# A change to a kernel

A Trainium2 kernel in raw Bass. Each change is traced through the code before it is run; then its result is given, and at the end why.

## The inputs

From the reference program:

~~~python
kernel_name = 'mk_lm_tower_d1_tok_ids256_r4_0626ef'
~~~

The reference program's inputs, by name, type and shape:

~~~text
x: int32 [8, 256]
L0_tok_emb: float32 [50257, 64]
L0_tok_W: float32 [64, 64, 9]
L0_tok_b: float32 [64]
L0_attn_W_ih_0: float32 [256, 64]
L0_attn_W_hh_0: float32 [256, 256]
L0_attn_b_ih_0: float32 [256]
L0_attn_b_hh_0: float32 [256]
L0_attn_W_ih_1: float32 [256, 256]
L0_attn_W_hh_1: float32 [256, 256]
L0_attn_b_ih_1: float32 [256]
L0_attn_b_hh_1: float32 [256]
L0_attn_fc_w: float32 [64, 256]
L0_attn_fc_b: float32 [64]
L0_ffn_router_w: float32 [8, 64]
L0_ffn_w1: float32 [8, 64, 64]
L0_ffn_b1: float32 [8, 64]
L0_ffn_w2: float32 [8, 64, 64]
L0_ffn_b2: float32 [8, 64]
~~~

## The kernel

This version passes the check below. Lines that stand in the diff are not repeated here, as marked.

~~~python
import concourse.bass as bass
from concourse import mybir
from contextlib import ExitStack
F32 = mybir.dt.float32
BF16 = mybir.dt.bfloat16
I32 = mybir.dt.int32
U32 = mybir.dt.uint32
ALU = mybir.AluOpType
ACT = mybir.ActivationFunctionType
AX = mybir.AxisListType
BATCH, TIME = 8, 256
VOCAB, D, TAPS = 50257, 64, 9
HID = 256
EXPERTS = 8
HALO = TAPS // 2
PAD = 2 * HALO
STEPS = 16
# ... lines 18 to 24 stand in the diff
FT = (WIN + 127) // 128
PAIRS = EXPERTS // 2
EPS = 1e-5
def hi(ap):
    return ap.bitcast(BF16)[..., 1::2]
def build(nc, ids, table, conv_w, conv_b, wih0, whh0, bih0, bhh0, wih1, whh1, bih1, bhh1,
          fc_w, fc_b, router, w1, b1, w2, b2, ident, sel, expert_no, out):
    out_v = out.rearrange("b t d -> t b d")
    with ExitStack() as ctx:
        def sb(name, shape, dt=F32):
            return ctx.enter_context(nc.sbuf_tensor(name, shape, dt))
        def bank(name):
            return ctx.enter_context(nc.psum_tensor(name, [128, 512], F32))
# ... lines 38 to 45 stand in the diff
        conv_sb = sb("conv_sb", [128, FT, D])
        fc_sb = sb("fc_sb", [128, KT, D])
        conv_bias = sb("conv_bias", [D, 1])
        fc_bias = sb("fc_bias", [D, 1])
        router_sb = sb("router_sb", [D, EXPERTS])
        w1_sb = sb("w1_sb", [D + 1, EXPERTS * D])
        w2_sb = sb("w2_sb", [128, PAIRS, D])
        b2_sb = sb("b2_sb", [EXPERTS, D])
        id_sb = sb("id_sb", [128, 128])
        sel_f = sb("sel_f", [PARTS * EXPERTS, PAIRS * 128])
        sel_sb = sb("sel_sb", [PARTS * EXPERTS, PAIRS * 128], BF16)
        eno_sb = sb("eno_sb", [128, EXPERTS])
        ones = sb("ones", [1, SUB * BATCH], BF16)
        half_neg = sb("half_neg", [128, 1])
        warm = sb("warm", [1, 1])
        ids_sb = sb("ids_sb", [TOK, TILES], I32)
        start_f = sb("start_f", [TOK, TILES])
        start_row = sb("start_row", [TOK, TILES], U32)
        row_now = sb("row_now", [TOK, 1], U32)
        window = sb("window", [TOK, WIN])
        winT = sb("winT", [128, FT, TOK])
        convT = sb("convT", [D, TOK])
        h_now = sb("h_now", [TOK, D])
        h_all = sb("h_all", [TOK, TILES * D])
# ... lines 70 to 76 stand in the diff
        h2 = sb("h2", [TOK, D])
        xn2 = sb("xn2", [TOK, D + 1])
        x2T = sb("x2T", [D + 1, TOK])
        hx = sb("hx", [TOK, D])
# ... lines 81 to 87 stand in the diff
        c1 = sb("c1", [TOK, EXPERTS])
        c2 = sb("c2", [TOK, EXPERTS])
        comb = sb("comb", [TOK, PARTS, EXPERTS])
        combT = sb("combT", [PARTS * EXPERTS, TOK])
        act = sb("act", [128, PAIRS, TOK])
        actc = sb("actc", [128, PAIRS, TOK])
        yT = sb("yT", [D, TOK])
        o_sb = sb("o_sb", [TOK, D])
        pre = [[bank(f"pre{l}{j}") for j in range(2)] for l in range(2)]
        bank_t, bank_a, bank_f, bank_u = bank("bank_t"), bank("bank_a"), bank("bank_f"), bank("bank_u")
        pre_v = [[p[:, 0:KT * SUB * 24].rearrange("p (m s c) -> p m s c", m=KT, s=SUB) for p in pl] for pl in pre]
        winT_ps = bank_t[:, :].rearrange("p (f t) -> p f t", t=TOK)
        cb_ps = winT_ps
        win4_ps, convT_ps = bank_a[0:64, 0:128], bank_a[0:D, 128:256]
        h_ps, xT_ps = bank_a[:, 256:256 + D], bank_a[0:D + 1, 320:448]
        fcT_ps, h2_ps, x2T_ps = bank_f[0:D, 0:128], bank_f[:, 128:128 + D], bank_f[0:D + 1, 192:320]
        logit_ps, combT_ps = bank_f[:, 320:328], bank_f[0:24, 336:464]
        u_ps = bank_u[:, :].rearrange("p (e t) -> p e t", t=TOK)
        yT_ps, y_ps = bank_u[0:D, 0:128], bank_u[:, 128:128 + D]
        ld_ids, ld_rnn0, ld_rnn1, ld_conv, ld_moe, ld_misc, ld_bias = (
            sem(n) for n in ("ld_ids", "ld_rnn0", "ld_rnn1", "ld_conv", "ld_moe", "ld_misc", "ld_bias"))
        init_done, split0, split1, split_own, moe_ready, starts_ready = (
            sem(n) for n in ("init_done", "split0", "split1", "split_own", "moe_ready", "starts_ready"))
        prod_done = [sem("prod_done0"), sem("prod_done1")]
        sum_done = [sem("sum_done0"), sem("sum_done1")]
        tanh_done = [sem("tanh_done0"), sem("tanh_done1")]
# ... lines 114 to 127 stand in the diff
        block = ctx.enter_context(nc.Block())
        FULL = dict(gather=True, l0=True, l1_old=True, l1_new=True, a=True, f1=True, f2=True)
        def only(**k):
            return {**dict.fromkeys(FULL, False), **k}
        FIRST = [(-1, only(a=True, gather=True)), (0, only(l0=True, l1_new=True, a=True, gather=True)),
                 (1, {**FULL, "f2": False}), (2, FULL)]
        LAST = [(TILES - 2, {**FULL, "gather": False}), (TILES - 1, {**FULL, "a": False, "gather": False}), (TILES, only(l1_old=True, f1=True, f2=True)),
                (TILES + 1, only(f2=True))]
        LOOP = (3, TILES - 2)
        def periods(eng, body):
            for i, has in FIRST:
                body(i, has)
            with eng.Fori(*LOOP) as i:
                body(i, FULL)
            for i, has in LAST:
                body(i, has)
        def reach(eng, semaphore, value):
            if isinstance(value, int) and value <= 0:
# ... lines 146 to 151 stand in the diff
        def l1_here(has, s):
            return has["l1_old"] if s < LAG else has["l1_new"]
        @block.sync
# ... lines 155 to 166 stand in the diff
            sp.dma_start(bias1[0:1, 0, :], bih1).then_inc(ld_rnn1, 16)
            sp.dma_start(b1_tmp[:], bhh1).then_inc(ld_rnn1, 16)
            sp.dma_start(w1_sb[0:D, :], w1).then_inc(ld_moe, 16)
            sp.dma_start(w1_sb[D:D + 1, :], b1).then_inc(ld_moe, 16)
            sp.dma_start(w2_sb[:], w2.rearrange("(g p) d -> p g d", p=128)).then_inc(ld_moe, 16)
            sp.dma_start(b2_sb[:], b2).then_inc(ld_moe, 16)
            sp.dma_start(router_sb[:], router).then_inc(ld_moe, 16)
            sp.dma_start(sel_f[:], sel).then_inc(ld_moe, 16)
            sp.dma_start(eno_sb[:], expert_no).then_inc(ld_moe, 16)
            def store(t):
                sp.wait_ge(o_done, t + 1)
                sp.dma_start(out_v[bass.ds(t * STEPS, STEPS), :, :], o_sb[:]).then_inc(stored, 16)
            with sp.Fori(0, TILES) as t:
                store(t)
            sp.wait_ge(stored, 16 * TILES)
        @block.gpsimd
        def _(pool):
            nc.gpsimd.memset(half_neg[:], -0.5).then_inc(init_done, 1)
            nc.gpsimd.memset(xn[:, D:D + 1], 1.0).then_inc(init_done, 1)
            nc.gpsimd.memset(xn2[:, D:D + 1], 1.0).then_inc(init_done, 1)
            pool.wait_ge(init_done, 6)
            pool.wait_ge(starts_ready, 1)
            def gather(t):
                reach(pool, win_t, t)
                reach(pool, gathered, 16 * t)
                nc.gpsimd.tensor_copy(row_now[:], start_row[:, bass.ds(t, 1)])
                pool.drain()
                pool.indirect_dma_start(out=window[:, :], out_offset=None, in_=table,
                                        in_offset=bass.IndirectOffsetOnAxis(ap=row_now[:, 0:1], axis=0)
# ... lines 196 to 203 stand in the diff
                    reach(pool, rw_done, t)
                    nc.gpsimd.tensor_tensor(gap[:, 0:1], top[:, 0:1], top[:, 1:2], ALU.subtract)
                    nc.gpsimd.tensor_tensor(gap[:, 1:2], top[:, 1:2], top[:, 0:1], ALU.subtract).then_inc(gap_done, 1)
                    waits_apart(pool, (topi_done, t + 1), (rw_done, t + 1))
                    nc.gpsimd.tensor_scalar(share[:], rw[:], 0.5, 0.5, ALU.mult, ALU.add).then_inc(share_done, 1)
                    waits_apart(pool, (share_done, t + 1))
                    nc.gpsimd.tensor_scalar(c1[:], eno_sb[:], top_f[:, 0:1], share[:, 0:1], ALU.is_equal, ALU.mult)
                    nc.gpsimd.tensor_scalar(c2[:], eno_sb[:], top_f[:, 1:2], share[:, 1:2], ALU.is_equal, ALU.mult).then_inc(c12, 1)
# ... lines 212 to 217 stand in the diff
                    nc.gpsimd.tensor_copy(h_all[:, bass.ds(t * D, D)], h_now[:]).then_inc(h_saved, 1)
                    waits_apart(pool, (st1, t + 1))
                    nc.gpsimd.tensor_scalar(ve1[:], mv1[:, 1:2], EPS, None, ALU.add).then_inc(var1, 1)
                    pool.wait_ge(var1, t + 1)
                    nc.gpsimd.tensor_tensor(rs1[:], ve1[:], half_neg[:], ALU.pow).then_inc(rs1_done, 1)
                    waits_apart(pool, (xT_t, t), (rs1_done, t + 1))
                    nc.gpsimd.tensor_scalar(xn[:, 0:D], h_now[:], mv1[:, 0:1], rs1[:], ALU.subtract, ALU.mult).then_inc(xn_done, 1)
                if has["f1"]:
                    t = i - 1
                    waits_apart(pool, (st2, t + 1))
                    nc.gpsimd.tensor_scalar(ve2[:], mv2[:, 1:2], EPS, None, ALU.add).then_inc(var2, 1)
                    pool.wait_ge(var2, t + 1)
                    nc.gpsimd.tensor_tensor(rs2[:], ve2[:], half_neg[:], ALU.pow).then_inc(rs2_done, 1)
                    waits_apart(pool, (x2T_t, t), (rs2_done, t + 1))
                    nc.gpsimd.tensor_scalar(xn2[:, 0:D], h2[:], mv2[:, 0:1], rs2[:], ALU.subtract, ALU.mult).then_inc(xn2_done, 1)
                    pool.wait_ge(xn2_done, t + 1)
                    reach(pool, o_done, t)
                    nc.gpsimd.tensor_tensor(hx[:], h2[:], xn2[:, 0:D], ALU.add).then_inc(hx_done, 1)
            periods(pool, body)
        @block.scalar
        def _(ac):
            ac.dma_start(conv_sb[:, 0:FT - 1, :], conv_w[0:(FT - 1) * 128, :].rearrange("(f p) d -> p f d", p=128)).then_inc(ld_conv, 16)
            ac.dma_start(conv_sb[0:WIN - (FT - 1) * 128, FT - 1, :], conv_w[(FT - 1) * 128:WIN, :]).then_inc(ld_conv, 16)
            ac.dma_start(fc_sb[:], fc_w.rearrange("(k p) d -> p k d", p=128)).then_inc(ld_conv, 16)
            ac.dma_start(conv_bias[:], conv_b).then_inc(ld_misc, 16)
            ac.dma_start(fc_bias[:], fc_b).then_inc(ld_misc, 16)
            ac.wait_ge(init_done, 6)
            nc.scalar.activation(warm[:], half_neg[0:1, :], ACT.Gelu)
            ac.wait_ge(ld_misc, 32)
            def tanh(l, i, s, slot):
                ac.wait_ge(sum_done[l], 16 * i + (s + 1 - LAG * l))
                nc.scalar.activation(hid[l][:, slot, :, 0, :], z[l][:], ACT.Tanh).then_inc(tanh_done[l], 1)
            def filler(i, has, s, b):
# ... lines 251 to 295 stand in the diff
                for s in range(STEPS):
                    if has["l0"]:
                        tanh(0, i, s, s)
                    filler(i, has, s, 0)
                    if l1_here(has, s):
                        tanh(1, i, s, (s - LAG) % STEPS)
                    filler(i, has, s, 1)
            periods(ac, body)
        @block.vector
        def _(dve):
            for l in range(2):
                nc.vector.memset(hid[l][:, STEPS - 1], 0.0).then_inc(init_done, 1)
            nc.vector.memset(ones[:], 1.0).then_inc(init_done, 1)
            dve.wait_ge(ld_ids, 16)
            nc.vector.tensor_scalar(start_f[:], ids_sb[:], float(-HALO), float(VOCAB - 1 + HALO), ALU.max, ALU.min).then_inc(split_own, 1)
            dve.wait_ge(split_own, 1)
            nc.vector.tensor_scalar(start_row[:], start_f[:], float(PAD - HALO), None, ALU.add).then_inc(starts_ready, 1)
            own = [1]
            def split(w, done):
                for p in (1, 2):
                    ins = nc.vector.tensor_tensor(w[:, p, :], w[:, p - 1, :], hi(w[:, p - 1, :]), ALU.subtract)
                    if p == 1:
                        own[0] += 1
                        ins.then_inc(split_own, 1)
# ... lines 320 to 329 stand in the diff
                dve.wait_ge(ld_rnn1, 64)
                nc.vector.tensor_tensor(bias1[:, 0, :], bias1[:, 0, :], b1_tmp[:], ALU.add).then_inc(split_own, 1)
# ... lines 332 to 338 stand in the diff
            def count(l, i, s):
                return 16 * i + (s + 1 - LAG * l)
            def add_groups(l, i, s, slot):
                dve.wait_ge(prod_done[l], count(l, i, s))
# ... lines 343 to 412 stand in the diff
                        nc.vector.tensor_tensor(o_sb[:], y_ps, hx[:], ALU.add).then_inc(o_done, 1)
            def body(i, has):
                for s in range(STEPS):
# ... lines 416 to 429 stand in the diff
        @block.tensor
        def _(pe):
            mm = nc.tensor.matmul
            pe.wait_ge(init_done, 6)
            pe.wait_ge(ld_conv, 64)
            def recurrent(l, i, s, slot):
                reach(pe, state_ready[l], 16 * i + (s - LAG * l))
                prev = (slot - 1) % STEPS
                for k in range(KT):
                    moving = hi(hid[l][:, prev, k].rearrange("p c b -> p (c b)"))
                    for m in range(KT):
                        for p in range(PARTS):
                            w = hi(whh_sb[l][:, p, k * HID + m * 128:k * HID + m * 128 + 128])
                            last = mm(pre_v[l][slot // SUB][:, m, slot % SUB, :], w, moving,
# ... lines 444 to 463 stand in the diff
                              hid[1][:, j * SUB:(j + 1) * SUB, k, 0, :],
# ... lines 465 to 559 stand in the diff
                for s in range(STEPS):
                    if has["l0"]:
                        recurrent(0, i, s, s)
                    filler(i, has, s, 0)
                    if l1_here(has, s):
                        recurrent(1, i, s, (s - LAG) % STEPS)
                    filler(i, has, s, 1)
            periods(pe, body)
_NAMES = ["ids", "table", "conv_w", "conv_b", "wih0", "whh0", "bih0", "bhh0", "wih1", "whh1", "bih1", "bhh1",
          "fc_w", "fc_b", "router", "w1", "b1", "w2", "b2", "ident", "sel", "expert_no"]
def kernel(**inputs):
    import numpy as np
    import concourse.bacc as bacc
    from concourse.bass_utils import run_bass_kernel_spmd
    v = {k: np.asarray(a) for k, a in inputs.items()}
    emb = v["L0_tok_emb"]
    selector = np.zeros((PARTS, EXPERTS, PAIRS, 2, D), np.float32)
    for e in range(EXPERTS):
        selector[:, e, e // 2, e % 2, :] = 1.0
    a = {
        "ids": v["x"].T.reshape(TILES, TOK).T,
        "table": np.concatenate([np.repeat(emb[:1], PAD, 0), emb, np.repeat(emb[-1:], PAD, 0)]),
        "conv_w": v["L0_tok_W"].transpose(2, 1, 0).reshape(WIN, D),
        "conv_b": v["L0_tok_b"].reshape(D, 1),
        "wih0": v["L0_attn_W_ih_0"].T, "whh0": v["L0_attn_W_hh_0"].T,
        "bih0": v["L0_attn_b_ih_0"].reshape(1, HID), "bhh0": v["L0_attn_b_hh_0"].reshape(1, HID),
        "wih1": v["L0_attn_W_ih_1"].T, "whh1": v["L0_attn_W_hh_1"].T,
        "bih1": v["L0_attn_b_ih_1"].reshape(1, HID), "bhh1": v["L0_attn_b_hh_1"].reshape(1, HID),
        "fc_w": v["L0_attn_fc_w"].T, "fc_b": v["L0_attn_fc_b"].reshape(D, 1),
        "router": v["L0_ffn_router_w"].T,
        "w1": v["L0_ffn_w1"].transpose(1, 0, 2).reshape(D, EXPERTS * D), "b1": v["L0_ffn_b1"].reshape(1, EXPERTS * D),
        "w2": v["L0_ffn_w2"].reshape(EXPERTS * D, D), "b2": v["L0_ffn_b2"],
        "ident": np.eye(128, dtype=np.float32),
        "sel": selector.reshape(PARTS * EXPERTS, PAIRS * 128),
        "expert_no": np.tile(np.arange(EXPERTS, dtype=np.float32), (TOK, 1)),
    }
    nc = bacc.Bacc("TRN2", target_bir_lowering=False, num_devices=1)
    arrays, args = {}, []
    for name in _NAMES:
        x = np.ascontiguousarray(a[name])
        arrays[f"in_{name}"] = x
        args.append(nc.dram_tensor(f"in_{name}", x.shape, mybir.dt.from_np(x.dtype), kind="ExternalInput").ap())
    out = nc.dram_tensor("out", (BATCH, TIME, D), F32, kind="ExternalOutput").ap()
    build(nc, *args, out)
    r = run_bass_kernel_spmd(nc, [arrays], core_ids=[0])
    return r.results[0]["out"]
~~~

## The check

Each version is built for the chip and then run in the instruction-level simulator with its race detector on. The run must end, and the outputs must be finite and agree with the reference within bounds. A version can fail by a data race, a semaphore race, a deadlock, NaN or inf, wrong values, a read of memory that it has not written, or a refusal by the build. The simulator fills memory that was never written with NaN and refuses most reads of bytes that still belong to an earlier tile.

## Change 1, to the kernel above

~~~diff
--- before.py
+++ after.py
@@ -18,7 +18,7 @@
 TOK = STEPS * BATCH
 TILES = TIME // STEPS
 SUB = 8
-LAG = SUB + 1
+LAG = SUB + 2
 PARTS = 3
 KT = HID // 128
 WIN = TAPS * D
@@ -38,8 +38,8 @@
         def sem(name):
             return ctx.enter_context(nc.semaphore(name))
         whh_sb = [sb(f"whh{l}", [128, PARTS, KT * HID]) for l in range(2)]
-        wih1_sb = sb("wih1_sb", [128, PARTS, KT * HID])
-        wih0_sb = sb("wih0_sb", [D + 1, PARTS, HID])
+        wih1_sb = sb("wih1_sb", [128, KT * HID])
+        wih0_sb = sb("wih0_sb", [D + 1, HID])
         bias1 = sb("bias1", [1, PARTS, HID])
         b_tmp = sb("b_tmp", [D + 1, HID])
         b1_tmp = sb("b1_tmp", [1, HID])
@@ -70,7 +70,7 @@
         stats1, mv1, ve1, rs1 = sb("stats1", [TOK, 6]), sb("mv1", [TOK, 2]), sb("ve1", [TOK, 1]), sb("rs1", [TOK, 1])
         stats2, mv2, ve2, rs2 = sb("stats2", [TOK, 6]), sb("mv2", [TOK, 2]), sb("ve2", [TOK, 1]), sb("rs2", [TOK, 1])
         xn = sb("xn", [TOK, D + 1])
-        xT = sb("xT", [D + 1, STEPS, PARTS, BATCH])
+        xT = sb("xT", [D + 1, STEPS * BATCH])
         hid = [sb(f"hid{l}", [128, STEPS, KT, PARTS, BATCH]) for l in range(2)]
         z = [sb(f"z{l}", [128, KT, BATCH]) for l in range(2)]
         fcT = sb("fcT", [D, TOK])
@@ -81,7 +81,6 @@
         top = sb("top", [TOK, 8])
         top_i = sb("top_i", [TOK, 8], U32)
         top_f = sb("top_f", [TOK, 2])
-        logit = sb("logit", [TOK, EXPERTS])
         gap = sb("gap", [TOK, 2])
         rw = sb("rw", [TOK, 2])
         share = sb("share", [TOK, 2])
@@ -114,14 +113,14 @@
         rest_done = [sem("rest_done0"), sem("rest_done1")]
         state_ready = [sem("state_ready0"), sem("state_ready1")]
         (gathered, win_t, win_sb, conv_done, conv_sb_done, h_t, h_sb, st1a, st1, var1, rs1_done, xn_done,
-         xT_t, xT_sb, xT_rest, xT_done) = (sem(n) for n in (
+         xT_t, xT_sb) = (sem(n) for n in (
              "gathered", "win_t", "win_sb", "conv_done", "conv_sb_done", "h_t", "h_sb", "st1a", "st1", "var1",
-             "rs1_done", "xn_done", "xT_t", "xT_sb", "xT_rest", "xT_done"))
+             "rs1_done", "xn_done", "xT_t", "xT_sb"))
         (fc_done, fc_sb_done, h2_t, h2_done, st2a, st2, var2, rs2_done, xn2_done, x2T_t, x2T_sb, logit_done, hx_done,
-         logit_sb, top_done, topi_done, gap_done, rw_done, c12, comb_hi, comb_rest, comb_done, combT_t, combT_sb,
+         top_done, topi_done, gap_done, rw_done, c12, comb_hi, comb_rest, comb_done, combT_t, combT_sb,
          u_done, cb_done, index_done, act_done, actc_done, y_done, yT_sb, y_t, o_done, stored) = (sem(n) for n in (
              "fc_done", "fc_sb_done", "h2_t", "h2_done", "st2a", "st2", "var2", "rs2_done", "xn2_done", "x2T_t", "x2T_sb",
-             "logit_done", "hx_done", "logit_sb", "top_done", "topi_done", "gap_done", "rw_done", "c12", "comb_hi",
+             "logit_done", "hx_done", "top_done", "topi_done", "gap_done", "rw_done", "c12", "comb_hi",
              "comb_rest", "comb_done", "combT_t", "combT_sb", "u_done", "cb_done", "index_done", "act_done", "actc_done",
              "y_done", "yT_sb", "y_t", "o_done", "stored"))
         h_saved, share_done = sem("h_saved"), sem("share_done")
@@ -146,6 +145,7 @@
                 return
             eng.wait_ge(semaphore, value)
         def waits_apart(eng, *waits):
+            waits = [(semaphore, v if isinstance(v, int) else eng.to_reg(v)) for semaphore, v in waits]
             eng.wait_ge(init_done, 6)
             for semaphore, value in waits:
                 reach(eng, semaphore, value)
@@ -155,12 +155,12 @@
         def _(sp):
             sp.dma_start(ids_sb[:], ids).then_inc(ld_ids, 16)
             sp.dma_start(id_sb[:], ident).then_inc(ld_conv, 16)
-            sp.dma_start(wih0_sb[0:D, 0, :], wih0).then_inc(ld_bias, 16)
-            sp.dma_start(wih0_sb[D:D + 1, 0, :], bih0).then_inc(ld_bias, 16)
+            sp.dma_start(wih0_sb[0:D, :], wih0).then_inc(ld_bias, 16)
+            sp.dma_start(wih0_sb[D:D + 1, :], bih0).then_inc(ld_bias, 16)
             sp.dma_start(b_tmp[D:D + 1, :], bhh0).then_inc(ld_bias, 16)
             sp.dma_start(whh_sb[0][:, 0, :].rearrange("p (k m) -> p k m", k=KT),
                          whh0.rearrange("(k p) m -> p k m", p=128)).then_inc(ld_rnn0, 16)
-            sp.dma_start(wih1_sb[:, 0, :].rearrange("p (k m) -> p k m", k=KT),
+            sp.dma_start(wih1_sb[:].rearrange("p (k m) -> p k m", k=KT),
                          wih1.rearrange("(k p) m -> p k m", p=128)).then_inc(ld_rnn1, 16)
             sp.dma_start(whh_sb[1][:, 0, :].rearrange("p (k m) -> p k m", k=KT),
                          whh1.rearrange("(k p) m -> p k m", p=128)).then_inc(ld_rnn1, 16)
@@ -196,8 +196,6 @@
                                         ).then_inc(gathered, 16)
             gather(0)
             def body(i, has):
-                if has["gather"]:
-                    gather(i + 2)
                 if has["f2"]:
                     t = i - 2
                     pool.wait_ge(top_done, t + 1)
@@ -212,6 +210,8 @@
                     pool.wait_ge(c12, t + 1)
                     reach(pool, combT_t, t)
                     nc.gpsimd.tensor_tensor(comb[:, 0, :], c1[:], c2[:], ALU.add).then_inc(comb_hi, 1)
+                if has["gather"]:
+                    gather(i + 2)
                 if has["a"]:
                     t = i + 1
                     pool.wait_ge(h_sb, t + 1)
@@ -251,45 +251,46 @@
                 at = (s, b)
                 if has["a"]:
                     t = i + 1
-                    if at in ((2, 0), (2, 1)):
-                        k = 2 * b
+                    if at == (4, 1):
                         ac.wait_ge(win_t, t + 1)
-                        nc.scalar.copy(winT[:, k:k + 2, :], winT_ps[:, k:k + 2, :]).then_inc(win_sb, 1)
-                    if at == (3, 0):
+                        nc.scalar.copy(winT[:, 0:2, :], winT_ps[:, 0:2, :]).then_inc(win_sb, 1)
+                    if at == (5, 0):
+                        nc.scalar.copy(winT[:, 2:4, :], winT_ps[:, 2:4, :]).then_inc(win_sb, 1)
+                    if at == (5, 1):
                         nc.scalar.copy(winT[0:64, 4, :], win4_ps).then_inc(win_sb, 1)
-                    if at == (8, 1):
+                    if at == (7, 0):
                         ac.wait_ge(conv_done, t + 1)
                         nc.scalar.activation(convT[:], convT_ps, ACT.Identity, bias=conv_bias[:]).then_inc(conv_sb_done, 1)
-                    if at == (9, 1):
+                    if at == (8, 0):
                         ac.wait_ge(h_t, t + 1)
                         reach(ac, xn_done, t)
                         nc.scalar.copy(h_now[:], h_ps).then_inc(h_sb, 1)
                     if at == (12, 1):
                         ac.wait_ge(xT_t, t + 1)
-                        nc.scalar.copy(xT[:, :, 0, :], xT_ps.rearrange("p (s b) -> p s b", b=BATCH)).then_inc(xT_sb, 1)
+                        nc.scalar.copy(xT[:], xT_ps).then_inc(xT_sb, 1)
                 if has["f1"]:
                     t = i - 1
-                    if at == (10, 0):
+                    if at == (11, 0):
                         ac.wait_ge(fc_done, t + 1)
                         nc.scalar.activation(fcT[:], fcT_ps, ACT.Identity, bias=fc_bias[:]).then_inc(fc_sb_done, 1)
-                    if at == (14, 1):
+                if has["f2"]:
+                    t = i - 2
+                    if at == (0, 0):
                         ac.wait_ge(x2T_t, t + 1)
                         nc.scalar.copy(x2T[:], x2T_ps).then_inc(x2T_sb, 1)
-                if has["f2"]:
-                    t = i - 2
-                    if at == (1, 1):
+                    if at == (4, 0):
                         ac.wait_ge(gap_done, t + 1)
-                        reach(ac, c12, t)
+                        reach(ac, share_done, t)
                         nc.scalar.activation(rw[:], gap[:], ACT.Tanh, scale=0.5).then_inc(rw_done, 1)
-                    if at == (5, 0):
-                        ac.wait_ge(combT_t, t + 1)
-                        nc.scalar.copy(combT[:], combT_ps).then_inc(combT_sb, 1)
-                    if at in ((5, 1), (6, 0), (6, 1), (7, 0)):
-                        g = (s * 2 + b) - 11
+                    if at in ((6, 0), (6, 1), (7, 1), (8, 1)):
+                        g = ((6, 0), (6, 1), (7, 1), (8, 1)).index(at)
                         if g == 0:
                             ac.wait_ge(u_done, t + 1)
                         nc.scalar.activation(act[:, g, :], u_ps[:, g, :], ACT.Gelu).then_inc(act_done, 1)
-                    if at == (13, 0):
+                    if at == (9, 0):
+                        ac.wait_ge(combT_t, t + 1)
+                        nc.scalar.copy(combT[:], combT_ps).then_inc(combT_sb, 1)
+                    if at == (14, 0):
                         ac.wait_ge(y_done, t + 1)
                         nc.scalar.copy(yT[:], yT_ps).then_inc(yT_sb, 1)
             def body(i, has):
@@ -320,10 +321,8 @@
                         dve.wait_ge(split_own, own[0])
                 ins.then_inc(done, 1)
             dve.wait_ge(ld_bias, 48)
-            nc.vector.tensor_tensor(wih0_sb[D:D + 1, 0, :], wih0_sb[D:D + 1, 0, :], b_tmp[D:D + 1, :], ALU.add).then_inc(split_own, 1)
+            nc.vector.tensor_tensor(wih0_sb[D:D + 1, :], wih0_sb[D:D + 1, :], b_tmp[D:D + 1, :], ALU.add).then_inc(split_own, 1)
             own[0] += 1
-            dve.wait_ge(split_own, own[0])
-            split(wih0_sb, split0)
             dve.wait_ge(ld_rnn0, 16)
             split(whh_sb[0], split0)
             def prepare_late():
@@ -332,7 +331,6 @@
                 own[0] += 1
                 dve.wait_ge(split_own, own[0])
                 split(bias1, split1)
-                split(wih1_sb, split1)
                 split(whh_sb[1], split1)
                 dve.wait_ge(ld_moe, 16 * 7)
                 nc.vector.tensor_copy(sel_sb[:], sel_f[:]).then_inc(moe_ready, 1)
@@ -343,70 +341,61 @@
                 nc.vector.tensor_reduce(
                     z[l][:], pre_v[l][slot // SUB][:, :, slot % SUB, :].rearrange("p m (c b) -> p m b c", c=PARTS),
                     axis=AX.X, op=ALU.add).then_inc(sum_done[l], 1)
-            def split_state(l, i, s, slot):
-                dve.wait_ge(tanh_done[l], count(l, i, s))
+            def split_state(l, i, s, slot, second):
                 h = hid[l][:, slot]
-                nc.vector.tensor_tensor(h[:, :, 1, :], h[:, :, 0, :], hi(h[:, :, 0, :]), ALU.subtract).then_inc(rest_done[l], 1)
-                dve.wait_ge(rest_done[l], count(l, i, s))
-                nc.vector.tensor_tensor(h[:, :, 2, :], h[:, :, 1, :], hi(h[:, :, 1, :]), ALU.subtract).then_inc(state_ready[l], 1)
+                if not second:
+                    dve.wait_ge(tanh_done[l], count(l, i, s))
+                    nc.vector.tensor_tensor(h[:, :, 1, :], h[:, :, 0, :], hi(h[:, :, 0, :]), ALU.subtract).then_inc(rest_done[l], 1)
+                else:
+                    dve.wait_ge(rest_done[l], count(l, i, s))
+                    nc.vector.tensor_tensor(h[:, :, 2, :], h[:, :, 1, :], hi(h[:, :, 1, :]), ALU.subtract).then_inc(state_ready[l], 1)
             def filler(i, has, s, b):
                 at = (s, b)
                 if has["a"]:
                     t = i + 1
-                    if at == (10, 0):
+                    if at == (9, 0):
                         dve.wait_ge(h_sb, t + 1)
                         reach(dve, xn_done, t)
                         nc.vector.bn_stats(stats1[:], h_now[:]).then_inc(st1a, 1)
-                    if at == (10, 1):
+                    if at == (9, 1):
                         waits_apart(dve, (st1a, t + 1))
                         nc.vector.bn_aggr(mv1[:], stats1[:]).then_inc(st1, 1)
-                    if at == (13, 0):
-                        dve.wait_ge(xT_sb, t + 1)
-                        nc.vector.tensor_tensor(xT[:, :, 1, :], xT[:, :, 0, :], hi(xT[:, :, 0, :]), ALU.subtract).then_inc(xT_rest, 1)
-                    if at == (13, 1):
-                        dve.wait_ge(xT_rest, t + 1)
-                        nc.vector.tensor_tensor(xT[:, :, 2, :], xT[:, :, 1, :], hi(xT[:, :, 1, :]), ALU.subtract).then_inc(xT_done, 1)
                 if has["f1"]:
                     t = i - 1
-                    if at == (11, 0):
+                    if at == (12, 1):
                         dve.wait_ge(h2_t, t + 1)
                         reach(dve, hx_done, t)
                         dve.wait_ge(h_saved, t + 1)
                         nc.vector.tensor_tensor(h2[:], h2_ps, h_all[:, bass.ds(t * D, D)], ALU.add).then_inc(h2_done, 1)
-                    if at == (11, 1):
+                    if at == (13, 0):
                         dve.wait_ge(h2_done, t + 1)
                         nc.vector.bn_stats(stats2[:], h2[:]).then_inc(st2a, 1)
-                    if at == (12, 0):
+                    if at == (13, 1):
                         waits_apart(dve, (st2a, t + 1))
                         nc.vector.bn_aggr(mv2[:], stats2[:]).then_inc(st2, 1)
                 if has["f2"]:
                     t = i - 2
-                    if at == (0, 0):
-                        dve.wait_ge(logit_done, t + 1)
-                        reach(dve, gap_done, t)
-                        nc.vector.tensor_copy(logit[:], logit_ps).then_inc(logit_sb, 1)
-                        waits_apart(dve, (logit_sb, t + 1))
-                        nc.vector.max(top[:], logit[:]).then_inc(top_done, 1)
-                    if at == (0, 1):
+                    if at == (2, 1):
+                        waits_apart(dve, (logit_done, t + 1))
+                        nc.vector.max(top[:], logit_ps).then_inc(top_done, 1)
+                    if at == (3, 0):
                         waits_apart(dve, (top_done, t + 1))
-                        nc.vector.max_index(top_i[:], top[:], logit[:]).then_inc(index_done, 1)
-                    if at == (1, 0):
+                        nc.vector.max_index(top_i[:], top[:], logit_ps).then_inc(index_done, 1)
+                    if at == (3, 1):
                         dve.wait_ge(index_done, t + 1)
-                        reach(dve, c12, t)
                         nc.vector.tensor_copy(top_f[:], top_i[:, 0:2]).then_inc(topi_done, 1)
-                    if at == (3, 0):
+                    if at == (6, 0):
                         dve.wait_ge(comb_hi, t + 1)
                         nc.vector.tensor_tensor(comb[:, 1, :], comb[:, 0, :], hi(comb[:, 0, :]), ALU.subtract).then_inc(comb_rest, 1)
-                    if at == (3, 1):
+                    if at == (6, 1):
                         dve.wait_ge(comb_rest, t + 1)
                         nc.vector.tensor_tensor(comb[:, 2, :], comb[:, 1, :], hi(comb[:, 1, :]), ALU.subtract).then_inc(comb_done, 1)
-                    k = 2 * s + b
-                    if 13 <= k < 17:
-                        g = k - 13
+                    g = 2 * s + b - 21
+                    if 0 <= g < PAIRS:
                         dve.wait_ge(act_done, PAIRS * t + (g + 1))
                         dve.wait_ge(cb_done, t + 1)
                         nc.vector.tensor_tensor(actc[:, g, :], act[:, g, :], cb_ps[:, g, :], ALU.mult).then_inc(actc_done, 1)
-                    if at == (14, 0):
+                    if at == (15, 0):
                         dve.wait_ge(y_t, t + 1)
                         dve.wait_ge(hx_done, t + 1)
                         reach(dve, stored, 16 * t)
@@ -416,14 +405,17 @@
                     slot1 = (s - LAG) % STEPS
                     if has["l0"]:
                         add_groups(0, i, s, s)
+                    if l1_here(has, s - 1):
+                        split_state(1, i, s - 1, (slot1 - 1) % STEPS, 1)
                     filler(i, has, s, 0)
                     if has["l0"]:
-                        split_state(0, i, s, s)
+                        split_state(0, i, s, s, 0)
+                        split_state(0, i, s, s, 1)
                     if l1_here(has, s):
                         add_groups(1, i, s, slot1)
                     filler(i, has, s, 1)
                     if l1_here(has, s):
-                        split_state(1, i, s, slot1)
+                        split_state(1, i, s, slot1, 0)
                 if isinstance(i, int) and i == -1:
                     prepare_late()
             periods(dve, body)
@@ -444,20 +436,16 @@
                                       start=False, stop=(k == KT - 1 and p == PARTS - 1), skip_group_check=True)
                 last.then_inc(prod_done[l], 1)
             def input0(j, m):
-                moving = hi(xT[:, j * SUB:(j + 1) * SUB].rearrange("p s c b -> p (s c b)"))
-                for p in range(PARTS):
-                    mm(pre_v[0][j][:, m].rearrange("p s c -> p (s c)"), hi(wih0_sb[:, p, m * 128:m * 128 + 128]),
-                       moving, start=(m == 0 and p == 0), stop=False, skip_group_check=True)
-            def input1(j, m):
-                dst = pre_v[1][j][:, m]
-                for k in range(KT):
-                    moving = hi(hid[0][:, j * SUB:(j + 1) * SUB, k].rearrange("p s c b -> p s (c b)"))
+                mm(pre_v[0][j][:, m, :, 0:BATCH], wih0_sb[:, m * 128:m * 128 + 128],
+                   xT[:, j * SUB * BATCH:(j + 1) * SUB * BATCH], start=(m == 0), stop=False, skip_group_check=True)
+            def input1(j, m, k):
+                dst = pre_v[1][j][:, m, :, 0:BATCH]
+                mm(dst, wih1_sb[:, k * HID + m * 128:k * HID + m * 128 + 128],
+                   hid[0][:, j * SUB:(j + 1) * SUB, k, 0, :], start=(m == 0 and k == 0), stop=False, skip_group_check=True)
+                if k == KT - 1:
                     for p in range(PARTS):
-                        mm(dst, hi(wih1_sb[:, p, k * HID + m * 128:k * HID + m * 128 + 128]), moving,
-                           start=(m == 0 and k == 0 and p == 0), stop=False, skip_group_check=True)
-                for p in range(PARTS):
-                    mm(dst[:, :, 0:BATCH], hi(bias1[:, p, m * 128:m * 128 + 128]),
-                       ones[:].rearrange("p (s b) -> p s b", b=BATCH), start=False, stop=False, skip_group_check=True)
+                        mm(dst, hi(bias1[:, p, m * 128:m * 128 + 128]),
+                           ones[:].rearrange("p (s b) -> p s b", b=BATCH), start=False, stop=False, skip_group_check=True)
             def fc(i, j):
                 for k in range(KT):
                     last = mm(fcT_ps[:, j * SUB * BATCH:(j + 1) * SUB * BATCH], fc_sb[:, k, :],
@@ -465,95 +453,101 @@
                               start=(k == 0), stop=(k == KT - 1), skip_group_check=True)
                 return last
             def filler(i, has, s, b):
+                w = 2 * s + b
                 at = (s, b)
-                if at == (0, 0) and has["l1_old"]:
-                    if isinstance(i, int) and i == TILES:
+                if w < 4 and has["l1_old"]:
+                    if isinstance(i, int) and i == TILES and w == 0:
                         pe.wait_ge(state_ready[0], 16 * TILES)
-                    input1(1, 0)
-                if at == (0, 1) and has["l1_old"]:
-                    input1(1, 1)
-                if s == 8 and has["l1_new"]:
-                    if isinstance(i, int) and i == 0 and b == 0:
-                        pe.wait_ge(split1, 3)
-                    input1(0, b)
+                    input1(1, w // 2, w % 2)
+                if 16 <= w < 20 and has["l1_new"]:
+                    if isinstance(i, int) and i == 0 and w == 16:
+                        pe.wait_ge(split1, 2)
+                    if w == 16:
+                        pe.wait_ge(state_ready[0], 16 * i + SUB)
+                    input1(0, w // 2 - 8, w % 2)
                 if at == (2, 1) and has["l0"]:
                     input0(1, 0)
-                if at == (3, 0) and has["l0"]:
+                if at == (5, 1) and has["l0"]:
                     input0(1, 1)
                 if has["a"]:
                     t = i + 1
-                    if at == (1, 0):
-                        pe.wait_ge(gathered, 16 * (t + 1))
-                        for f in range(3):
-                            nc.tensor.transpose(winT_ps[:, f, :], window[:, f * 128:(f + 1) * 128], id_sb[:])
-                    if at == (1, 1):
-                        nc.tensor.transpose(winT_ps[:, 3, :], window[:, 384:512], id_sb[:])
-                        nc.tensor.transpose(win4_ps, window[:, 512:576], id_sb[:]).then_inc(win_t, 1)
-                    k = 2 * s + b - 11
-                    if 0 <= k < FT:
-                        if k == 0:
+                    f = 2 * (w - 6)
+                    if 0 <= f < FT:
+                        if f == 0:
+                            pe.wait_ge(gathered, 16 * (t + 1))
+                        for f in range(f, min(f + 2, FT)):
+                            rows = min(128, WIN - f * 128)
+                            dst = winT_ps[:, f, :] if f < FT - 1 else win4_ps
+                            last = nc.tensor.transpose(dst, window[:, f * 128:f * 128 + rows], id_sb[:])
+                        if f == FT - 1:
+                            last.then_inc(win_t, 1)
+                    f = 2 * (w - 12)
+                    if 0 <= f < FT:
+                        if f == 0:
                             pe.wait_ge(win_sb, 3 * (t + 1))
-                        rows = 128 if k < FT - 1 else WIN - (FT - 1) * 128
-                        last = mm(convT_ps, conv_sb[0:rows, k, :], winT[0:rows, k, :], start=(k == 0), stop=(k == FT - 1))
-                        if k == FT - 1:
+                        for f in range(f, min(f + 2, FT)):
+                            rows = min(128, WIN - f * 128)
+                            last = mm(convT_ps, conv_sb[0:rows, f, :], winT[0:rows, f, :], start=(f == 0), stop=(f == FT - 1))
+                        if f == FT - 1:
                             last.then_inc(conv_done, 1)
-                    if at == (9, 0):
+                    if at == (7, 1):
                         waits_apart(pe, (conv_sb_done, t + 1))
                         nc.tensor.transpose(h_ps, convT[:], id_sb[0:D, 0:D]).then_inc(h_t, 1)
                     if at == (12, 0):
                         pe.wait_ge(xn_done, t + 1)
                         nc.tensor.transpose(xT_ps, xn[:], id_sb[:]).then_inc(xT_t, 1)
-                    if at == (14, 1):
-                        pe.wait_ge(xT_done, t + 1)
+                    if at == (14, 0):
+                        pe.wait_ge(xT_sb, t + 1)
                         if isinstance(i, int) and i == -1:
-                            pe.wait_ge(split0, 2)
+                            pe.wait_ge(split_own, 2)
+                            pe.wait_ge(split0, 1)
                         input0(0, 0)
                     if at == (15, 0):
                         input0(0, 1)
                 if has["f1"]:
                     t = i - 1
-                    if at == (2, 0):
+                    if at == (4, 0):
                         fc(i, 0)
-                    if at == (9, 1):
+                    if at == (10, 1):
                         pe.wait_ge(state_ready[1], 16 * (t + 1))
                         fc(i, 1).then_inc(fc_done, 1)
-                    if at == (10, 1):
+                    if at == (11, 1):
                         waits_apart(pe, (fc_sb_done, t + 1))
                         nc.tensor.transpose(h2_ps, fcT[:], id_sb[0:D, 0:D]).then_inc(h2_t, 1)
-                    if at == (14, 0):
+                    if at == (15, 1):
                         pe.wait_ge(xn2_done, t + 1)
                         nc.tensor.transpose(x2T_ps, xn2[:], id_sb[:]).then_inc(x2T_t, 1)
-                    if at == (15, 1):
+                if has["f2"]:
+                    t = i - 2
+                    if at == (2, 0):
                         pe.wait_ge(x2T_sb, t + 1)
-                        if isinstance(i, int) and i == 1:
+                        if isinstance(i, int) and i == 2:
                             pe.wait_ge(ld_moe, 16 * 7)
                             pe.wait_ge(moe_ready, 1)
                         mm(logit_ps, x2T[0:D, :], router_sb[:], start=True, stop=True).then_inc(logit_done, 1)
-                if has["f2"]:
-                    t = i - 2
-                    if at in ((3, 1), (4, 0), (4, 1), (5, 0)):
-                        g = 2 * s + b - 7
-                        if g == 0:
+                    if w in (9, 10):
+                        if w == 9:
                             reach(pe, o_done, t)
-                        last = mm(u_ps[:, g, :], w1_sb[:, g * 128:(g + 1) * 128], x2T[:], start=True, stop=True)
-                        if g == PAIRS - 1:
+                        for g in range(2 * (w - 9), 2 * (w - 9) + 2):
+                            last = mm(u_ps[:, g, :], w1_sb[:, g * 128:(g + 1) * 128], x2T[:], start=True, stop=True)
+                        if w == 10:
                             last.then_inc(u_done, 1)
-                    if at == (4, 1):
+                    if at == (7, 0):
                         pe.wait_ge(comb_done, t + 1)
                         nc.tensor.transpose(combT_ps, comb[:].rearrange("p c e -> p (c e)"), id_sb[:]).then_inc(combT_t, 1)
-                    if at == (6, 0):
+                    if at == (10, 0):
                         pe.wait_ge(combT_sb, t + 1)
                         for g in range(PAIRS):
                             last = mm(cb_ps[:, g, :], sel_sb[:, g * 128:(g + 1) * 128], hi(combT[:]), start=True, stop=True)
                         last.then_inc(cb_done, 1)
-                    k = 2 * s + b - 20
-                    if 0 <= k < PAIRS:
-                        if k == 0:
+                    if w in (25, 26):
+                        if w == 25:
                             pe.wait_ge(actc_done, PAIRS * (t + 1))
-                        mm(yT_ps, w2_sb[:, k, :], actc[:, k, :], start=(k == 0), stop=False)
-                    if k == PAIRS:
+                        for g in range(2 * (w - 25), 2 * (w - 25) + 2):
+                            mm(yT_ps, w2_sb[:, g, :], actc[:, g, :], start=(g == 0), stop=False)
+                    if w == 27:
                         mm(yT_ps, b2_sb[:], combT[0:EXPERTS, :], start=False, stop=True).then_inc(y_done, 1)
-                    if at == (13, 1):
+                    if at == (14, 1):
                         waits_apart(pe, (yT_sb, t + 1))
                         nc.tensor.transpose(y_ps, yT[:], id_sb[0:D, 0:D]).then_inc(y_t, 1)
             def body(i, has):
~~~

### Trace

1. Hunks in order.
- `LAG` 9 → 10: moves layer-1 slots `(s - LAG) % STEPS`, `l1_here`, and the counts on `prod_done/sum_done/tanh_done/state_ready[1]`.
- `wih1_sb`, `wih0_sb`, `xT` lose the `PARTS` axis; `logit` and semaphores `xT_rest`, `xT_done`, `logit_sb` go.
- `waits_apart` turns non-int values into registers with `eng.to_reg`.
- SP loads follow the new shapes.
- Pool: `gather(i + 2)` moves after the f2 block.
- ACT filler is retimed; the `x2T` copy moves to f2 (0,0); the `rw` write waits on `share_done`.
- DVE prologue drops `split(wih0_sb)` and `split(wih1_sb)`, so `split0`, `split1` and `own` change.
- `split_state` is cut into two halves.
- DVE filler is retimed; `max` and `max_index` read `logit_ps` (bank_f); the `gap_done` and `c12` waits go.
- DVE body calls `split_state(1, i, s - 1, ..., 1)` one step late.
- `input0`/`input1` become fp32 matmuls onto columns `0:BATCH` of each 24-wide group in the `pre` banks.
- PE filler is retimed; waits on `split_own`, `split0`, `split1`, `state_ready[0]` change.

2. PSUM content of the `pre` banks. `input0` now writes `pre_v[0][j][:, m, :, 0:BATCH]`, 8 of 24 columns per step, with `start=(m == 0)`. `recurrent` then writes all 24 columns with `start=False`. Do columns 8..23 add onto stale data? The Trainium skill, PSUM — Partial Sum Buffer, states that a `first_mm` matmul clears the written-bits of the whole bank on the quadrants written, and that a later write overwrites where the bit is clear. All 128 partitions are written, so columns 8..23 are overwritten at k=0, p=0 and accumulated afterwards. `input1` starts only at m=0, k=0. `add_groups` sums three column groups, all written. Closed.

3. Operand legality. `input0`: fp32 stationary [65,128], fp32 moving [65,64], output [128,8,8], 64 columns. `input1`: fp32 [128,128] against `hid[0][:, ..., k, 0, :]` [128,8,8], the same form as `fc`. `max_index(top_i, top, logit_ps)` has one PSUM tensor input. `logit_ps` is written by the matmul that raises `logit_done`, which DVE awaits at (2,1). Nothing here is refused on the printed lines.

4. Prologue counts. `split_own` reaches 1 after `start_f` and 2 after the bias add; `own` = 2. PE waits `split_own >= 2`, which also covers `ld_bias` 48. `split(whh_sb[0])` raises `split_own` to 3 and waits for 3, so both DVE increments are complete. `split0` ends at 1, and PE waits for 1. `split1` ends at 2 (bias1, whh1), and PE waits for 2; DVE's `ld_rnn1 >= 64` before them covers `wih1_sb`. The counts agree.

5. The delayed second half of `split_state`. `l1_here(has, s)` returns `has["l1_old"] if s < LAG`. At s = 0 the call is `l1_here(has, -1)`, so `l1_old` of the current period. It handles slot (6 - 1) = 5, whose first half ran at s = 15 of the previous period under `l1_new`.
- i = -1: neither flag, nothing.
- i = 0: `l1_old` False. s = 0..10 test s-1 = -1..9, all skipped. s = 10 does the first half of slot 0; s = 11 does its second half with `count(1,0,10)` = 1. First halves run to s = 15, slot 5, count 6.
- i = 1, s = 0: `count(1,1,-1)` = 16 + 0 - 10 = 6, met; `state_ready[1]` becomes 6. PE `recurrent(1,1,0)` waits 16 - 10 = 6. DVE's preceding `add_groups(0,1,0)` needs only `recurrent(0,1,0)`, issued earlier on PE. No cycle.
- i = 16: `l1_old` True, `l1_new` False. s = 0 finishes period 15's last step; s = 10 tests s-1 = 9 and finishes count 256. The total is 256.
- i = 17: `l1_old` False, nothing.
`fc(i,1)` at (10,1) waits `16*(t+1)` = 16i; the DVE step s = 10 gives 16i + 10 - 10 = 16i, after `add_groups(0,i,10)`, whose product PE issued before (10,1). The sequence holds.

6. `fc` reads of `hid[1]`. `fc(i,0)` at (4,0) reads slots 0..7; slot 7 is tanh'd at s = 1. `recurrent(1,i,3)` waited `state_ready[1] >= 16i - 7`, beyond the 16i - 8 of slot 7. Slot 0 is rewritten at s = 10, through `prod_done[1]` from later matmuls. `fc(i,1)` reads 8..15, rewritten from s = 2 of the next period. Ordered.

7. `pre[1]` timing. `input1(1, ·)` at w = 0..3 precedes the first use of slot 8 at s = 2. The previous read of slot 15 was s = 9 of the period before. `input1(0, ·)` at w = 16..19 precedes slot 0 at s = 10, and slot 7 was summed at s = 1. It needs `hid[0]` slot 7: `state_ready[0] >= 16i + 8` is awaited. For `input1(1)`, `recurrent(0,i,0)` waited 16i; i = 16 waits explicitly.

8. bank_f, where `logit_ps`, `fcT_ps`, `x2T_ps`, `combT_ps` and `h2_ps` all lie. Order on PE in a period with f1 and f2: logits at (2,0), `fc(i, 0)` at (4,0) writing `fcT_ps` on partitions 0..63. DVE reads `logit_ps` on all 128 partitions at (2,1) and (3,0). Is the (3,0) `max_index` complete before `fc(i,0)` writes the bank? DVE order at s = 3: `add_groups(0,3)`, second half for layer 1, `max_index`, `split_state(0,i,3,·,0)`, `split_state(0,i,3,·,1)`. PE at s = 4 first runs `recurrent(0,i,4)`, waiting `state_ready[0] >= 16i + 4`, raised by the last of those. The Trainium skill, PSUM — Partial Sum Buffer, says the VectorE queue is strict FIFO, and two VectorE instructions with a semaphore wait lie between. Closed while `l0` holds, i = 2..15.

9. The same place at i = 16 = `TILES`: `only(l1_old=True, f1=True, f2=True)`, no `l0`. PE runs `recurrent(1,16,3)`, waiting `state_ready[1] >= 256 + 3 - 10 = 249`. That increment comes from `split_state(1, i, 2, ·, 1)` with count 256 + 3 - 10 = 249, issued at s = 3 before `filler(i, has, 3, 0)`, so before `max_index`. PE's filler (3,1): w = 7, `a` False, nothing. At s = 4 there is no `recurrent(0)`, and filler (4,0) issues `fc(16, 0)` with no wait. Meanwhile DVE, just after raising 249, runs `max_index(top_i, top, logit_ps)`. No semaphore PE has awaited follows `max_index`: `index_done` is awaited only by DVE, and `comb_done` only at (7,0). So a TensorE write into bank_f quadrants 0 and 1 is unordered with a VectorE read of those quadrants. The PSUM page counts that as a collision even at disjoint columns. The old code read `logit_ps` at (0,0), with `split_state(1)` after it and before the next `recurrent(1)`; the delayed half removed that chain.

10. Remaining places, briefly.
- `x2T` copy at ACT (0,0) precedes logits through `x2T_sb`.
- `top` rewrite: the previous period's `comb_done` chain reaches PE before logits, so the `gap_done` and `c12` removals are covered.
- bank_t: `win_sb` reaches PE at w = 12, before `cb_ps` at (10,0); `actc_done` at w = 25 precedes the next transposes.
- bank_a: `win4_ps`, conv, `h_ps`, `xT_ps` chain through `win_sb`, `conv_sb_done`, `xn_done`.
- bank_u: `cb_done` and `act_done` gate `actc`, then `yT_ps`.
- Pool's later gather waits `win_t >= i + 2`, raised at PE (4,0), which needs nothing from Pool beyond the previous gather.
- `eng.to_reg` is not described; the Trainium skill does not say.

11. Weighing. Steps 2 to 7 and 10 close, and no deadlock appears in the counts. Step 9 leaves an unordered PE write and DVE read on bank_f in period 16, with no wait on any printed line between them. The forecast is a data race, a PSUM bank conflict between `fc(16, 0)` and `max_index`; a pass needs the detector to judge by bytes only.

Verdict before the run: it fails with a data race (chance of passing: 27 in 100).

### Result

The version failed with a data race.

~~~text
PsumBankConflict: PSUM bank conflict (core 0): PE WRITE(bank_f) and the earlier DVE READ(bank_f) both use PSUM bank 6, partitions 0-31, and nothing orders them: the earlier instruction is DVE instruction #1748 and engine PE is only synchronized with DVE instructions through #1747.
Prior Instruction I-2423 : DVE MaxIndex wait:S[top_done]>=15 out=[dt.uint32@top_i_set:[[8, 128], [1, 8]]] in=[dt.float32@top_set:[[8, 128], [1, 8]], dt.float32@bank_f_set+320:[[512, 128], [1, 8]]]  update:S[index_done]++1
Current Instruction I-5423 :  PE Matmult out=[dt.float32@bank_f_set:[[512, 64], [1, 64]]] in=[dt.float32@hid1_set:[[768, 128], [48, 8], [1, 8]], dt.float32@fc_sb_set:[[128, 128], [1, 64]]] start_tensor_calc=True stop_tensor_calc=False tile_size=(128, 64) tile_position=(0, 0) 
~~~

## Trying a fix

Step 9 found this: I-2423 is `max_index` with `top_done` >= 15, hence t = 14 in period 16; I-5423 is `fc(16, 0)` writing `fcT_ps`. PE knows DVE only through #1747, one short of #1748. PE must await `index_done` before that write.

~~~diff
--- before.py
+++ after.py
@@ -508,4 +508,5 @@
                     t = i - 1
                     if at == (4, 0):
+                        reach(pe, index_done, t)
                         fc(i, 0)
                     if at == (10, 1):
~~~

With t = i - 1, the wait asks for 15 in period 16, exactly the increment of the reported `max_index`; period 1 asks for 0 and is skipped. `max_index` needs only `logit_done`, raised by PE at (2,0), so no cycle arises. DVE awaits each `index_done` itself before the next increment. The other bank_f hand-overs carry waits; a second fault hidden behind this one remains the main risk. Chance of passing: 86 in 100.

The patched version passed the check.

The pass bears out the wait: at i = 16 `fc` now follows the end of `max_index`, a cure; no chip ran it. Periods 2 to 15 were already ordered through `state_ready[0]`, so the wait adds a new order in period 16 alone. "`max_index` needs only `logit_done`" is false: it waits for `top_done`, behind `rest_done[1]` in DVE's queue. No cycle follows. Moving `fc(i, 0)` to (4,1), behind `recurrent(1, 16, 4)`, would also order it.

## Why change 1 failed

By the PSUM page that step 9 uses, a TensorE write and a VectorE read of one bank and quadrant collide when they overlap in time, even at disjoint columns. A chip would then raise a collision error, and `max_index` could read wrong logits (not run).

Before the change, `logit_ps` was copied at (0,0), ahead of the `split_state(1, 16, 0, ...)` increment to 248, which `recurrent(1, 16, 1)` awaited before `fc` at (2,0).

The trace in hindsight. Step 9 decided it. Its last clause, "the delayed half removed that chain", is false: with an undelayed `split_state` for layer 1 at s = 3, the increment after `max_index` would still be 250, which PE awaits only in `recurrent(1, 16, 4)`, after `fc(16, 0)` at (4,0). The chain went because the read of `logit_ps` moved to (3,0), one step before `fc`, where the old copy stood two steps before it.

Step 10 is right that `gather(i + 2)` waits for a `win_t` that PE raises at (4,0), but its "needs nothing from Pool beyond the previous gather" is false: the logits at (2,0) need `x2T_sb`, hence Pool's `xn2_done` from the prior period. No cycle results, and the patched version ran to its end.

Step 10 left `eng.to_reg` open; the version built and ran. Step 11's doubt is settled: for two engines in PSUM, as here, the detector judges by bank and quadrant, not by bytes only.

To carry over. When two engines use one PSUM bank and quadrant and the only ordering is a borrowed wait from another stage, recheck each period where that stage's flag is off, here a peeled last one.
